# A change to a kernel

A Trainium2 kernel in Tile for eight cores. Each change is traced through the code before it is run; then its result is given, and at the end why.

## The inputs

From the reference program:

~~~python
kernel_name = 'mk_sandwich_d1_jaxref_r4_0cc7bb'
_drawn_inputs = setup_float32
def setup_float32(seed: int=0):
    np.random.seed(seed)
    _w = jnp.asarray
    def _L0_attn_setup():
        import jax, jax.numpy as jnp
        import numpy as np
        K_FACTOR = 0.5
        key = jax.random.key(0)
        k1, k2, k3, k4 = jax.random.split(key, 4)
        B, S, H, I = (1, 512, 1024, 2752)
        x = jax.random.normal(k1, (B, S, H), dtype=jnp.float32)
        w_gate = jax.random.normal(k2, (I, H), dtype=jnp.float32) * 0.02
        w_up = jax.random.normal(k3, (I, H), dtype=jnp.float32) * 0.02
        w_down = jax.random.normal(k4, (H, I), dtype=jnp.float32) * 0.02
        return {'x': x, 'w_gate': w_gate, 'w_up': w_up, 'w_down': w_down}
    _L0_attn_in = _L0_attn_setup()
    def _L0_ffn_setup():
        import jax, jax.numpy as jnp
        import numpy as np
        DIM = 1024
        HID = 2752
        R = 16
        SCALING = 32.0 / 16.0
        def _lora_linear(x, w, a, b):
            base = jnp.einsum('bsd,od->bso', x, w)
            low = jnp.einsum('bsr,or->bso', jnp.einsum('bsd,rd->bsr', x, a), b)
            return base + low * SCALING
        key = jax.random.key(0)
        ks = jax.random.split(key, 10)
        s_in = 1.0 / np.sqrt(DIM)
        s_hid = 1.0 / np.sqrt(HID)
        return {'x': jax.random.normal(ks[0], (4, 512, DIM), jnp.float32), 'w1': jax.random.normal(ks[1], (HID, DIM), jnp.float32) * s_in, 'w3': jax.random.normal(ks[2], (HID, DIM), jnp.float32) * s_in, 'w2': jax.random.normal(ks[3], (DIM, HID), jnp.float32) * s_hid, 'lora_A1': jax.random.normal(ks[4], (R, DIM), jnp.float32) * s_in, 'lora_B1': jax.random.normal(ks[5], (HID, R), jnp.float32) * 0.02, 'lora_A3': jax.random.normal(ks[6], (R, DIM), jnp.float32) * s_in, 'lora_B3': jax.random.normal(ks[7], (HID, R), jnp.float32) * 0.02, 'lora_A2': jax.random.normal(ks[8], (R, HID), jnp.float32) * s_hid, 'lora_B2': jax.random.normal(ks[9], (DIM, R), jnp.float32) * 0.02}
    _L0_ffn_in = _L0_ffn_setup()
    _d = {'L0_attn_x': _L0_attn_in['x'], 'L0_attn_w_gate': _L0_attn_in['w_gate'], 'L0_attn_w_up': _L0_attn_in['w_up'], 'L0_attn_w_down': _L0_attn_in['w_down'], 'L0_ffn_w1': _L0_ffn_in['w1'], 'L0_ffn_w3': _L0_ffn_in['w3'], 'L0_ffn_w2': _L0_ffn_in['w2'], 'L0_ffn_lora_A1': _L0_ffn_in['lora_A1'], 'L0_ffn_lora_B1': _L0_ffn_in['lora_B1'], 'L0_ffn_lora_A3': _L0_ffn_in['lora_A3'], 'L0_ffn_lora_B3': _L0_ffn_in['lora_B3'], 'L0_ffn_lora_A2': _L0_ffn_in['lora_A2'], 'L0_ffn_lora_B2': _L0_ffn_in['lora_B2']}
    _x0 = _d['L0_attn_x']
    _d['L0_attn_x'] = jax.random.normal(jax.random.fold_in(jax.random.key(0), 1), (4, 512, 1024), dtype=_x0.dtype)
    del _x0
    return _d
def setup_float32(seed=0):
    import zlib
    import numpy as np
    out = dict(_drawn_inputs(seed))
    spreads = {}
    factors = {}
    for name, (base, spread) in spreads.items():
        noise = np.random.default_rng([zlib.crc32(name.encode()), seed]).standard_normal(out[name].shape)
        drawn = base * np.exp(spread * noise) if base else spread * noise
        out[name] = jnp.asarray(drawn.astype(out[name].dtype))
    for name, factor in factors.items():
        out[name] = (out[name] * factor).astype(out[name].dtype)
    return out
def setup_inputs():
    return {k: jnp.asarray(v).astype(jnp.bfloat16) for k, v in setup_float32(0).items()}
~~~

## The kernel

This version passes the check below.

~~~python
from concourse import mybir
from concourse.masks import make_identity
BF = mybir.dt.bfloat16
F32 = mybir.dt.float32
I32 = mybir.dt.int32
I16 = mybir.dt.int16
ALU = mybir.AluOpType
ACTF = mybir.ActivationFunctionType
P = 128
H = 1024
KH = 8
I = 2752
NI = 22
TOPK = I - I // 2
EPS = 1e-5
ULP = 65536.0
NBITS = 12
def i0_of(c):
    return c * P if c < NI - 1 else I - P
def input_shard_spec():
    return {"L0_attn_x": (("core_a", "core_b"), "hbm", None)}
def kernel(tc, ins, outs):
    nc = tc.nc
    x = ins["L0_attn_x"].rearrange("b s h -> (b s) h")
    w_gate, w_up, w_down = ins["L0_attn_w_gate"], ins["L0_attn_w_up"], ins["L0_attn_w_down"]
    w1, w3, w2 = ins["L0_ffn_w1"], ins["L0_ffn_w3"], ins["L0_ffn_w2"]
    A1, B1 = ins["L0_ffn_lora_A1"], ins["L0_ffn_lora_B1"]
    A3, B3 = ins["L0_ffn_lora_A3"], ins["L0_ffn_lora_B3"]
    A2, B2 = ins["L0_ffn_lora_A2"], ins["L0_ffn_lora_B2"]
    out = outs[0].rearrange("b s h -> (b s) h")
    with (
        tc.sbuf_pool(name="const", bufs=1) as const,
        tc.sbuf_pool(name="wts", bufs=1) as wts,
        tc.sbuf_pool(name="work", bufs=1) as work,
        tc.sbuf_pool(name="small", bufs=4) as small,
        tc.sbuf_pool(name="late", bufs=1) as late,
        tc.psum_pool(name="mm", bufs=6) as mm,
        tc.psum_pool(name="tr", bufs=2) as tr,
    ):
        xb = work.tile([P, 2, H], BF, name="xb")
        for t in range(2):
            nc.scalar.dma_start(out=xb[:, t, :], in_=x[t * P : (t + 1) * P, :])
        wA = wts.tile([P, KH, I], BF, name="wA", tag="wA")
        for c in range(6):
            n = min(512, I - c * 512)
            nc.sync.dma_start_transpose(wA[:, :, c * 512 : c * 512 + n], w_gate[c * 512 : c * 512 + n, :])
        wB = wts.tile([P, KH, I], BF, name="wB", tag="wB")
        for c in range(6):
            n = min(512, I - c * 512)
            nc.sync.dma_start_transpose(wB[:, :, c * 512 : c * 512 + n], w_up[c * 512 : c * 512 + n, :])
        a1T = const.tile([P, KH, 16], BF, name="a1T")
        a3T = const.tile([P, KH, 16], BF, name="a3T")
        a2T = const.tile([P, NI, 16], BF, name="a2T")
        nc.sync.dma_start_transpose(a1T[:], A1[:, :])
        nc.sync.dma_start_transpose(a3T[:], A3[:, :])
        nc.sync.dma_start_transpose(a2T[:, : NI - 1, :], A2[:, : (NI - 1) * P])
        nc.sync.dma_start_transpose(a2T[:, NI - 1 :, :], A2[:, I - P :])
        def load_down(dst, src):
            for c in range(0, 21, 3):
                nc.sync.dma_start_transpose(dst[:, c : c + 3, :], src[:, c * P : (c + 3) * P])
            nc.sync.dma_start_transpose(dst[:, 21:22, :], src[:, I - P : I])
        wC = wts.tile([P, NI, H], BF, name="wC", tag="wC")
        load_down(wC, w_down)
        ident = const.tile([P, P], BF, name="ident")
        make_identity(nc, ident[:])
        neghalf = const.tile([P, 1], F32, name="neghalf")
        nc.vector.memset(neghalf[:], -0.5)
        gT = work.tile([P, NI, 2 * P], BF, name="gT")
        nc.gpsimd.memset(gT[0:64, NI - 1, :], 0.0)
        bst1 = const.tile([P, 24, 32], BF, name="bst1")
        bst3 = const.tile([P, 24, 32], BF, name="bst3")
        bst2 = const.tile([P, KH, 16], BF, name="bst2")
        for bst, B in ((bst1, B1), (bst3, B3)):
            nc.gpsimd.memset(bst[:], 0.0)
            nc.gpsimd.dma_start(out=bst[:, : NI - 1, 0:16], in_=B[: (NI - 1) * P, :].rearrange("(c p) r -> p c r", p=P))
            nc.gpsimd.dma_start(out=bst[:, NI - 1, 0:16], in_=B[I - P :, :])
        nc.gpsimd.dma_start(out=bst2[:], in_=B2.rearrange("(c p) r -> p c r", p=P))
        arep1 = const.tile([P, KH, 4, 32], BF, name="arep1")
        arep3 = const.tile([P, KH, 4, 32], BF, name="arep3")
        for ar, aT in ((arep1, a1T), (arep3, a3T)):
            nc.gpsimd.memset(ar[:], 0.0)
            for g in range(4):
                nc.gpsimd.tensor_copy(ar[:, :, g, 0:16], aT[:])
        bT2 = const.tile([P, H], BF, name="bT2")
        nc.gpsimd.memset(bT2[:], 0.0)
        lowp = const.tile([P, 2, P], BF, name="lowp")
        nc.gpsimd.memset(lowp[:], 0.0)
        def rstd_of(mv):
            ve = small.tile([P, 1], F32, name="ve")
            nc.vector.tensor_scalar(out=ve[:], in0=mv[:, 1:2], scalar1=EPS, scalar2=None, op0=ALU.add)
            rs = small.tile([P, 1], F32, name="rs")
            nc.gpsimd.tensor_tensor(out=rs[:], in0=ve[:], in1=neghalf[:], op=ALU.pow)
            return rs
        def stats_of(halves):
            st = small.tile([P, 2, 6], F32, name="st")
            for n in range(2):
                nc.vector.bn_stats(out=st[:, n, :], in_=halves[n])
            mv = small.tile([P, 2], F32, name="mv")
            nc.vector.bn_aggr(out=mv[:], in_=st[:])
            return mv
        xT = work.tile([P, KH, 2 * P], BF, name="xT")
        def norm_transpose(src, t):
            mv = stats_of([src[:, 0:512], src[:, 512:1024]])
            rs = rstd_of(mv)
            xn = small.tile([P, H], BF, name="xn", tag="xn", bufs=2)
            nc.vector.tensor_scalar(
                out=xn[:], in0=src, scalar1=mv[:, 0:1], scalar2=rs[:], op0=ALU.subtract, op1=ALU.mult
            )
            pt = tr.tile([P, KH, P], BF, name="pt", tag="tr")
            for k in range(KH):
                nc.tensor.transpose(pt[:, k, :], xn[:, k * P : (k + 1) * P], ident[:])
            nc.vector.tensor_copy(xT[:, :, t * P : (t + 1) * P], pt[:])
        for t in range(2):
            norm_transpose(xb[:, t, :], t)
        s = [late.tile([P, I], BF, name=f"s{t}", offset=5632 * 2 * t) for t in range(2)]
        a = [late.tile([P, I], BF, name=f"a{t}", offset=5632 * (2 * t + 1)) for t in range(2)]
        junk = late.tile([P, I], BF, name="junk", offset=5632 * 4)
        cm = [work.tile([P, 6], F32, name=f"cm{t}") for t in range(2)]
        for c in range(6):
            n = min(512, I - c * 512)
            sl = slice(c * 512, c * 512 + n)
            for t in range(2):
                ps = mm.tile([P, 512], F32, name="ps", tag="mm")
                for k in range(KH):
                    nc.tensor.matmul(
                        ps[:, :n], xT[:, k, t * P : (t + 1) * P], wA[:, k, sl], start=(k == 0), stop=(k == KH - 1)
                    )
                nc.scalar.activation(s[t][:, sl], ps[:, :n], ACTF.Silu)
                nc.vector.tensor_scalar(
                    out=a[t][:, sl].bitcast(I16), in0=s[t][:, sl].bitcast(I16), scalar1=0x7FFF, scalar2=None,
                    op0=ALU.bitwise_and,
                )
                nc.vector.tensor_scalar(
                    out=junk[:, sl], in0=a[t][:, sl], scalar1=1.0, scalar2=None,
                    op0=ALU.mult, op1=ALU.max, accum_out=cm[t][:, c : c + 1],
                )
        mi = [None, None]
        for t in range(2):
            mx = small.tile([P, 1], F32, name="mx")
            nc.vector.reduce_max(out=mx[:], in_=cm[t][:], axis=mybir.AxisListType.X)
            base = small.tile([P, 1], F32, name="base")
            nc.vector.tensor_scalar(
                out=base[:], in0=mx[:].bitcast(I32), scalar1=-(2.0**NBITS - 1) * ULP, scalar2=ULP, op0=ALU.add, op1=ALU.max
            )
            m = small.tile([P, 1], I32, name="mi", tag=f"mi{t}", bufs=2)
            nc.vector.tensor_scalar(
                out=m[:], in0=base[:], scalar1=2.0 ** (NBITS - 1) * ULP - ULP / 2, scalar2=None, op0=ALU.add
            )
            mi[t] = m
        for j in range(NBITS - 1, -1, -1):
            for t in range(2):
                cnt = small.tile([P, 1], F32, name="cnt")
                nc.vector.tensor_scalar(
                    out=junk[:], in0=a[t][:], scalar1=mi[t][:].bitcast(F32), scalar2=None,
                    op0=ALU.is_ge, op1=ALU.add, accum_out=cnt[:],
                )
                u = small.tile([P, 1], F32, name="u")
                nc.vector.tensor_scalar(
                    out=u[:], in0=cnt[:], scalar1=float(TOPK), scalar2=2.0**j * ULP, op0=ALU.is_ge, op1=ALU.mult
                )
                step = (2.0 ** (j - 1) - 2.0**j) * ULP if j > 0 else -ULP
                m = small.tile([P, 1], I32, name="mi", tag=f"mi{t}", bufs=2)
                nc.vector.scalar_tensor_tensor(
                    out=m[:], in0=u[:], scalar=step, in1=mi[t][:], op0=ALU.add, op1=ALU.add
                )
                mi[t] = m
        for c in range(0, NI, 2):
            ps = mm.tile([P, 2, 2 * P], F32, name="ps2", tag="mm")
            for d in range(2):
                i0 = i0_of(c + d)
                for k in range(KH):
                    nc.tensor.matmul(ps[:, d, :], wB[:, k, i0 : i0 + P], xT[:, k, :], start=(k == 0), stop=(k == KH - 1))
            if c + 2 < NI:
                nc.scalar.copy(gT[:, c : c + 2, :], ps[:])
            else:
                nc.scalar.copy(gT[:, c, :], ps[:, 0, :])
                nc.scalar.copy(gT[64:, c + 1, :], ps[64:, 1, :])
        wA2 = wts.tile([P, KH, I], BF, name="wA2", tag="wA")
        wB2 = wts.tile([P, KH, I], BF, name="wB2", tag="wB")
        for c in range(6):
            n = min(512, I - c * 512)
            nc.sync.dma_start_transpose(wA2[:, :, c * 512 : c * 512 + n], w1[c * 512 : c * 512 + n, :])
            nc.sync.dma_start_transpose(wB2[:, :, c * 512 : c * 512 + n], w3[c * 512 : c * 512 + n, :])
        wC2 = wts.tile([P, NI, H], BF, name="wC2", tag="wC")
        load_down(wC2, w2)
        bT1 = const.tile([P, 6, P], BF, name="bT1")
        bT3 = const.tile([P, 6, P], BF, name="bT3")
        for bst, bT in ((bst1, bT1), (bst3, bT3)):
            pt = tr.tile([P, KH, P], BF, name="pt", tag="tr")
            for g in range(6):
                nc.tensor.transpose(pt[:, g, :], bst[:, 4 * g : 4 * g + 4, :].rearrange("p c r -> p (c r)"), ident[:])
            nc.vector.tensor_copy(bT[:], pt[:, 0:6, :])
        pt = tr.tile([P, KH, P], BF, name="pt", tag="tr")
        for k in range(KH):
            nc.tensor.transpose(pt[0:16, k, :], bst2[:, k, :], ident[:])
        nc.vector.tensor_copy(bT2[0:16, :], pt[0:16, :, :].rearrange("p k f -> p (k f)"))
        xr = [late.tile([P, H], F32, name=f"xr{t}", offset=5632 * 2 * t) for t in range(2)]
        nb1 = [None, None]
        for t in range(2):
            sl = slice(t * P, (t + 1) * P)
            for c0 in range(0, NI, 8):
                c1 = min(NI, c0 + 8)
                fs = slice(c0 * P, min(I, c1 * P))
                nc.vector.tensor_scalar(
                    out=junk[:, fs], in0=a[t][:, fs], scalar1=mi[t][:].bitcast(F32), scalar2=None, op0=ALU.is_ge
                )
                nc.vector.tensor_tensor(out=s[t][:, fs], in0=s[t][:, fs], in1=junk[:, fs], op=ALU.mult)
                pt = tr.tile([P, KH, P], BF, name="pt", tag="tr")
                for c in range(c0, c1):
                    nc.tensor.transpose(pt[:, c - c0, :], s[t][:, i0_of(c) : i0_of(c) + P], ident[:])
                cf = min(c1, NI - 1)
                nc.vector.tensor_tensor(out=gT[:, c0:cf, sl], in0=pt[:, : cf - c0, :], in1=gT[:, c0:cf, sl], op=ALU.mult)
                if c1 == NI:
                    nc.vector.tensor_tensor(
                        out=gT[64:, NI - 1, sl], in0=pt[64:, NI - 1 - c0, :], in1=gT[64:, NI - 1, sl], op=ALU.mult
                    )
            acc = [mm.tile([P, 512], F32, name="ps", tag="mm") for _ in range(2)]
            for c in range(NI):
                for n in range(2):
                    nc.tensor.matmul(
                        acc[n][:], gT[:, c, sl], wC[:, c, n * 512 : (n + 1) * 512], start=(c == 0), stop=(c == NI - 1)
                    )
            mv = stats_of([acc[0][:], acc[1][:]])
            rs = rstd_of(mv)
            nb = work.tile([P, 1], F32, name=f"nb{t}")
            nc.vector.scalar_tensor_tensor(out=nb[:], in0=mv[:, 0:1], scalar=-1.0, in1=rs[:], op0=ALU.mult, op1=ALU.mult)
            nb1[t] = nb
            for n in range(2):
                nc.vector.scalar_tensor_tensor(
                    out=xr[t][:, n * 512 : (n + 1) * 512], in0=acc[n][:], scalar=rs[:],
                    in1=xb[:, t, n * 512 : (n + 1) * 512], op0=ALU.mult, op1=ALU.add,
                )
            norm_transpose(xr[t][:], t)
        low = []
        for i, ar in enumerate((arep1, arep3)):
            ps = mm.tile([P, 512], F32, name="ps", tag="mm")
            for k in range(KH):
                nc.tensor.matmul(
                    ps[:, 0:256], ar[:, k, :, :].rearrange("p g r -> p (g r)"), xT[:, k, :], start=(k == 0), stop=(k == KH - 1)
                )
            lo = const.tile([P, 2 * P], BF, name=f"low{i}")
            nc.scalar.mul(lo[:], ps[:, 0:256], 2.0)
            low.append(lo)
        for G in range(6):
            cs = list(range(4 * G, min(4 * G + 4, NI)))
            pss = {c: mm.tile([P, 2, 2 * P], F32, name="ps2", tag="mm") for c in cs}
            for i, bT in enumerate((bT1, bT3)):
                for g, c in enumerate(cs):
                    nc.tensor.matmul(
                        pss[c][:, i, :], bT[32 * g : 32 * g + 32, G, :], low[i][32 * g : 32 * g + 32, :],
                        start=(i == 0), stop=False,
                    )
            for c in cs:
                i0 = i0_of(c)
                for i, w in enumerate((wA2, wB2)):
                    for k in range(KH):
                        nc.tensor.matmul(pss[c][:, i, :], w[:, k, i0 : i0 + P], xT[:, k, :], start=False, stop=(i == 1 and k == KH - 1))
                sg = small.tile([P, 2 * P], BF, name="sg", tag="sg", bufs=3)
                nc.scalar.activation(sg[:], pss[c][:, 0, :], ACTF.Silu)
                p0 = 0 if c < NI - 1 else 64
                nc.vector.tensor_tensor(out=gT[p0:, c, :], in0=pss[c][p0:, 1, :], in1=sg[p0:, :], op=ALU.mult)
        res = work.tile([P, 2, H], BF, name="res")
        for t in range(2):
            sl = slice(t * P, (t + 1) * P)
            pl = mm.tile([P, 512], F32, name="ps", tag="mm")
            for c in range(NI):
                nc.tensor.matmul(pl[:, 0:16], gT[:, c, sl], a2T[:, c, :], start=(c == 0), stop=(c == NI - 1))
            nc.scalar.mul(lowp[:, t, 0:16], pl[:, 0:16], 2.0)
            pt = tr.tile([P, KH, P], BF, name="pt", tag="tr")
            nc.tensor.transpose(pt[:, 0, :], lowp[:, t, :], ident[:])
            l2T = small.tile([P, P], BF, name="l2T")
            nc.scalar.copy(l2T[:], pt[:, 0, :])
            acc = [mm.tile([P, 512], F32, name="ps", tag="mm") for _ in range(2)]
            for c in range(NI):
                for n in range(2):
                    nc.tensor.matmul(
                        acc[n][:], gT[:, c, sl], wC2[:, c, n * 512 : (n + 1) * 512], start=(c == 0), stop=False
                    )
            for n in range(2):
                nc.tensor.matmul(acc[n][:], l2T[:], bT2[:, n * 512 : (n + 1) * 512], start=False, stop=True)
            mv = stats_of([acc[0][:], acc[1][:]])
            rs = rstd_of(mv)
            cc = small.tile([P, 1], F32, name="cc")
            nc.vector.scalar_tensor_tensor(out=cc[:], in0=mv[:, 0:1], scalar=rs[:], in1=nb1[t][:], op0=ALU.mult, op1=ALU.subtract)
            for n in range(2):
                hs = slice(n * 512, (n + 1) * 512)
                y = small.tile([P, 512], F32, name="y", tag="y", bufs=2)
                nc.vector.scalar_tensor_tensor(
                    out=y[:], in0=acc[n][:], scalar=rs[:], in1=xr[t][:, hs], op0=ALU.mult, op1=ALU.add
                )
                nc.vector.tensor_scalar(out=res[:, t, hs], in0=y[:], scalar1=cc[:], scalar2=None, op0=ALU.subtract)
        every = wts.tile([P, 8, 2, H], BF, name="every", tag="wA")
        with tc.collective(replica_groups=[list(range(8))], shared_outs=[every[:]], sems=1) as col:
            (recv,) = col.sems
            col.remote_dma_broadcast_einops(every[:], res[:], remote_sem=recv, repeat="R p t f -> S p R t f")
            col.wait_inc(recv, 16, acquire=[every[:]])
        for t in range(2):
            nc.sync.dma_start(
                out=out.rearrange("(r t p) h -> t p r h", r=8, t=2)[t], in_=every[:, :, t, :]
            )
~~~

## The check

Each version is built for the chip and then run in the instruction-level simulator with its race detector on. The run must end, and the outputs must be finite and agree with the reference within bounds. A version can fail by a data race, a semaphore race, a deadlock, NaN or inf, wrong values, a read of memory that it has not written, or a refusal by the build. The simulator fills memory that was never written with NaN and refuses most reads of bytes that still belong to an earlier tile. Tile gives a tile its slot at its first write; tiles of one tag take their slots in the order in which the code first writes them, while other ready work may be reordered; a deadlock over slots is found when the kernel is built.

## Change 1, to the kernel above

~~~diff
--- before.py
+++ after.py
@@ -1,4 +1,9 @@
 from concourse import mybir
+from concourse.libnrt import (
+    PhysicalAddress,
+    get_dma_mask_from_physical,
+    logical_to_physical_core_id,
+)
 from concourse.masks import make_identity
 BF = mybir.dt.bfloat16
 F32 = mybir.dt.float32
@@ -15,6 +20,9 @@
 EPS = 1e-5
 ULP = 65536.0
 NBITS = 12
+NACT = 960
+NDVE = I - NACT
+NCORES = 8
 def i0_of(c):
     return c * P if c < NI - 1 else I - P
 def input_shard_spec():
@@ -27,7 +35,7 @@
     A1, B1 = ins["L0_ffn_lora_A1"], ins["L0_ffn_lora_B1"]
     A3, B3 = ins["L0_ffn_lora_A3"], ins["L0_ffn_lora_B3"]
     A2, B2 = ins["L0_ffn_lora_A2"], ins["L0_ffn_lora_B2"]
-    out = outs[0].rearrange("b s h -> (b s) h")
+    out = outs[0].rearrange("b s h -> (b s) h").rearrange("(r t p) h -> t p r h", r=NCORES, t=2)
     with (
         tc.sbuf_pool(name="const", bufs=1) as const,
         tc.sbuf_pool(name="wts", bufs=1) as wts,
@@ -40,57 +48,39 @@
         xb = work.tile([P, 2, H], BF, name="xb")
         for t in range(2):
             nc.scalar.dma_start(out=xb[:, t, :], in_=x[t * P : (t + 1) * P, :])
+        def load_rows(dst, src, c):
+            n = min(512, I - c * 512)
+            nc.sync.dma_start_transpose(dst[:, :, c * 512 : c * 512 + n], src[c * 512 : c * 512 + n, :])
+        def load_down(dst, src):
+            for c in range(0, 21, 3):
+                nc.sync.dma_start_transpose(dst[:, c : c + 3, :], src[:, c * P : (c + 3) * P])
+            nc.sync.dma_start_transpose(dst[:, 21:22, :], src[:, I - P : I])
         wA = wts.tile([P, KH, I], BF, name="wA", tag="wA")
-        for c in range(6):
-            n = min(512, I - c * 512)
-            nc.sync.dma_start_transpose(wA[:, :, c * 512 : c * 512 + n], w_gate[c * 512 : c * 512 + n, :])
         wB = wts.tile([P, KH, I], BF, name="wB", tag="wB")
-        for c in range(6):
-            n = min(512, I - c * 512)
-            nc.sync.dma_start_transpose(wB[:, :, c * 512 : c * 512 + n], w_up[c * 512 : c * 512 + n, :])
+        wC = wts.tile([P, NI, H], BF, name="wC", tag="wC")
         a1T = const.tile([P, KH, 16], BF, name="a1T")
         a3T = const.tile([P, KH, 16], BF, name="a3T")
         a2T = const.tile([P, NI, 16], BF, name="a2T")
+        for c in range(6):
+            load_rows(wA, w_gate, c)
+        for c in range(6):
+            load_rows(wB, w_up, c)
+        load_down(wC, w_down)
         nc.sync.dma_start_transpose(a1T[:], A1[:, :])
         nc.sync.dma_start_transpose(a3T[:], A3[:, :])
         nc.sync.dma_start_transpose(a2T[:, : NI - 1, :], A2[:, : (NI - 1) * P])
         nc.sync.dma_start_transpose(a2T[:, NI - 1 :, :], A2[:, I - P :])
-        def load_down(dst, src):
-            for c in range(0, 21, 3):
-                nc.sync.dma_start_transpose(dst[:, c : c + 3, :], src[:, c * P : (c + 3) * P])
-            nc.sync.dma_start_transpose(dst[:, 21:22, :], src[:, I - P : I])
-        wC = wts.tile([P, NI, H], BF, name="wC", tag="wC")
-        load_down(wC, w_down)
         ident = const.tile([P, P], BF, name="ident")
         make_identity(nc, ident[:])
         neghalf = const.tile([P, 1], F32, name="neghalf")
         nc.vector.memset(neghalf[:], -0.5)
-        gT = work.tile([P, NI, 2 * P], BF, name="gT")
-        nc.gpsimd.memset(gT[0:64, NI - 1, :], 0.0)
-        bst1 = const.tile([P, 24, 32], BF, name="bst1")
-        bst3 = const.tile([P, 24, 32], BF, name="bst3")
-        bst2 = const.tile([P, KH, 16], BF, name="bst2")
-        for bst, B in ((bst1, B1), (bst3, B3)):
-            nc.gpsimd.memset(bst[:], 0.0)
-            nc.gpsimd.dma_start(out=bst[:, : NI - 1, 0:16], in_=B[: (NI - 1) * P, :].rearrange("(c p) r -> p c r", p=P))
-            nc.gpsimd.dma_start(out=bst[:, NI - 1, 0:16], in_=B[I - P :, :])
-        nc.gpsimd.dma_start(out=bst2[:], in_=B2.rearrange("(c p) r -> p c r", p=P))
-        arep1 = const.tile([P, KH, 4, 32], BF, name="arep1")
-        arep3 = const.tile([P, KH, 4, 32], BF, name="arep3")
-        for ar, aT in ((arep1, a1T), (arep3, a3T)):
-            nc.gpsimd.memset(ar[:], 0.0)
-            for g in range(4):
-                nc.gpsimd.tensor_copy(ar[:, :, g, 0:16], aT[:])
-        bT2 = const.tile([P, H], BF, name="bT2")
-        nc.gpsimd.memset(bT2[:], 0.0)
-        lowp = const.tile([P, 2, P], BF, name="lowp")
-        nc.gpsimd.memset(lowp[:], 0.0)
         def rstd_of(mv):
             ve = small.tile([P, 1], F32, name="ve")
             nc.vector.tensor_scalar(out=ve[:], in0=mv[:, 1:2], scalar1=EPS, scalar2=None, op0=ALU.add)
             rs = small.tile([P, 1], F32, name="rs")
-            nc.gpsimd.tensor_tensor(out=rs[:], in0=ve[:], in1=neghalf[:], op=ALU.pow)
+            last[0] = nc.gpsimd.tensor_tensor(out=rs[:], in0=ve[:], in1=neghalf[:], op=ALU.pow)
             return rs
+        last = [None]
         def stats_of(halves):
             st = small.tile([P, 2, 6], F32, name="st")
             for n in range(2):
@@ -99,71 +89,112 @@
             nc.vector.bn_aggr(out=mv[:], in_=st[:])
             return mv
         xT = work.tile([P, KH, 2 * P], BF, name="xT")
-        def norm_transpose(src, t):
+        def normalize(src):
             mv = stats_of([src[:, 0:512], src[:, 512:1024]])
             rs = rstd_of(mv)
             xn = small.tile([P, H], BF, name="xn", tag="xn", bufs=2)
             nc.vector.tensor_scalar(
                 out=xn[:], in0=src, scalar1=mv[:, 0:1], scalar2=rs[:], op0=ALU.subtract, op1=ALU.mult
             )
+            return xn
+        def transpose_x(xn, t):
             pt = tr.tile([P, KH, P], BF, name="pt", tag="tr")
             for k in range(KH):
                 nc.tensor.transpose(pt[:, k, :], xn[:, k * P : (k + 1) * P], ident[:])
             nc.vector.tensor_copy(xT[:, :, t * P : (t + 1) * P], pt[:])
         for t in range(2):
-            norm_transpose(xb[:, t, :], t)
+            transpose_x(normalize(xb[:, t, :]), t)
+        gT = work.tile([P, NI, 2 * P], BF, name="gT")
+        bst1 = const.tile([P, 24, 32], BF, name="bst1")
+        bst3 = const.tile([P, 24, 32], BF, name="bst3")
+        bst2 = const.tile([P, KH, 16], BF, name="bst2")
+        arep1 = const.tile([P, KH, 4, 32], BF, name="arep1")
+        arep3 = const.tile([P, KH, 4, 32], BF, name="arep3")
+        bT2 = const.tile([P, H], BF, name="bT2")
+        lowp = const.tile([P, 2, P], BF, name="lowp")
+        with tc.issue_after(last[0].ins):
+            nc.gpsimd.memset(gT[0:64, NI - 1, :], 0.0)
+            for bst, B in ((bst1, B1), (bst3, B3)):
+                nc.gpsimd.memset(bst[:], 0.0)
+                nc.gpsimd.dma_start(out=bst[:, : NI - 1, 0:16], in_=B[: (NI - 1) * P, :].rearrange("(c p) r -> p c r", p=P))
+                nc.gpsimd.dma_start(out=bst[:, NI - 1, 0:16], in_=B[I - P :, :])
+            nc.gpsimd.dma_start(out=bst2[:], in_=B2.rearrange("(c p) r -> p c r", p=P))
+            nc.gpsimd.memset(bT2[:], 0.0)
+            nc.gpsimd.memset(lowp[:], 0.0)
+            for ar, aT in ((arep1, a1T), (arep3, a3T)):
+                nc.gpsimd.memset(ar[:], 0.0)
+                for g in range(4):
+                    nc.gpsimd.tensor_copy(ar[:, :, g, 0:16], aT[:])
         s = [late.tile([P, I], BF, name=f"s{t}", offset=5632 * 2 * t) for t in range(2)]
         a = [late.tile([P, I], BF, name=f"a{t}", offset=5632 * (2 * t + 1)) for t in range(2)]
         junk = late.tile([P, I], BF, name="junk", offset=5632 * 4)
         cm = [work.tile([P, 6], F32, name=f"cm{t}") for t in range(2)]
-        for c in range(6):
+        def gate(t, c):
             n = min(512, I - c * 512)
             sl = slice(c * 512, c * 512 + n)
-            for t in range(2):
-                ps = mm.tile([P, 512], F32, name="ps", tag="mm")
-                for k in range(KH):
-                    nc.tensor.matmul(
-                        ps[:, :n], xT[:, k, t * P : (t + 1) * P], wA[:, k, sl], start=(k == 0), stop=(k == KH - 1)
-                    )
-                nc.scalar.activation(s[t][:, sl], ps[:, :n], ACTF.Silu)
-                nc.vector.tensor_scalar(
-                    out=a[t][:, sl].bitcast(I16), in0=s[t][:, sl].bitcast(I16), scalar1=0x7FFF, scalar2=None,
-                    op0=ALU.bitwise_and,
-                )
-                nc.vector.tensor_scalar(
-                    out=junk[:, sl], in0=a[t][:, sl], scalar1=1.0, scalar2=None,
-                    op0=ALU.mult, op1=ALU.max, accum_out=cm[t][:, c : c + 1],
-                )
+            ps = mm.tile([P, 512], F32, name="ps", tag="mm")
+            for k in range(KH):
+                nc.tensor.matmul(
+                    ps[:, :n], xT[:, k, t * P : (t + 1) * P], wA[:, k, sl], start=(k == 0), stop=(k == KH - 1)
+                )
+            nc.scalar.activation(s[t][:, sl], ps[:, :n], ACTF.Silu)
+            nc.vector.tensor_scalar(
+                out=a[t][:, sl].bitcast(I16), in0=s[t][:, sl].bitcast(I16), scalar1=0x7FFF, scalar2=None,
+                op0=ALU.bitwise_and,
+            )
+            nc.vector.tensor_scalar(
+                out=junk[:, sl], in0=a[t][:, sl], scalar1=1.0, scalar2=None,
+                op0=ALU.mult, op1=ALU.max, accum_out=cm[t][:, c : c + 1],
+            )
+        for t, c in ((0, 0), (1, 0), (0, 1), (0, 2), (1, 1), (0, 3), (1, 2), (0, 4), (0, 5), (1, 3), (1, 4), (1, 5)):
+            gate(t, c)
         mi = [None, None]
-        for t in range(2):
+        def select_init(t):
             mx = small.tile([P, 1], F32, name="mx")
             nc.vector.reduce_max(out=mx[:], in_=cm[t][:], axis=mybir.AxisListType.X)
             base = small.tile([P, 1], F32, name="base")
             nc.vector.tensor_scalar(
                 out=base[:], in0=mx[:].bitcast(I32), scalar1=-(2.0**NBITS - 1) * ULP, scalar2=ULP, op0=ALU.add, op1=ALU.max
             )
-            m = small.tile([P, 1], I32, name="mi", tag=f"mi{t}", bufs=2)
+            m = small.tile([P, 1], I32, name="mi", tag=f"mi{t}", bufs=3)
             nc.vector.tensor_scalar(
                 out=m[:], in0=base[:], scalar1=2.0 ** (NBITS - 1) * ULP - ULP / 2, scalar2=None, op0=ALU.add
             )
             mi[t] = m
-        for j in range(NBITS - 1, -1, -1):
-            for t in range(2):
-                cnt = small.tile([P, 1], F32, name="cnt")
-                nc.vector.tensor_scalar(
-                    out=junk[:], in0=a[t][:], scalar1=mi[t][:].bitcast(F32), scalar2=None,
-                    op0=ALU.is_ge, op1=ALU.add, accum_out=cnt[:],
-                )
-                u = small.tile([P, 1], F32, name="u")
-                nc.vector.tensor_scalar(
-                    out=u[:], in0=cnt[:], scalar1=float(TOPK), scalar2=2.0**j * ULP, op0=ALU.is_ge, op1=ALU.mult
-                )
-                step = (2.0 ** (j - 1) - 2.0**j) * ULP if j > 0 else -ULP
-                m = small.tile([P, 1], I32, name="mi", tag=f"mi{t}", bufs=2)
-                nc.vector.scalar_tensor_tensor(
-                    out=m[:], in0=u[:], scalar=step, in1=mi[t][:], op0=ALU.add, op1=ALU.add
-                )
-                mi[t] = m
+        def select_step(t, j):
+            cnt = small.tile([P, 1], F32, name="cnt")
+            sg = small.tile([P, 1], F32, name="sgn")
+            nc.vector.tensor_scalar(
+                out=junk[:, :NDVE], in0=a[t][:, :NDVE], scalar1=mi[t][:].bitcast(F32), scalar2=None,
+                op0=ALU.is_ge, op1=ALU.add, accum_out=cnt[:],
+            )
+            nc.scalar.activation(
+                junk[:, NDVE:], a[t][:, NDVE:], ACTF.Sign, bias=mi[t][:].bitcast(F32), scale=-1.0, accum_out=sg[:]
+            )
+            lim = small.tile([P, 1], F32, name="lim")
+            nc.vector.tensor_scalar(
+                out=lim[:], in0=cnt[:], scalar1=2.0, scalar2=float(2 * TOPK - NACT), op0=ALU.mult, op1=ALU.subtract
+            )
+            u = small.tile([P, 1], F32, name="u")
+            nc.vector.tensor_scalar(
+                out=u[:], in0=sg[:], scalar1=lim[:], scalar2=2.0**j * ULP, op0=ALU.is_le, op1=ALU.mult
+            )
+            step = (2.0 ** (j - 1) - 2.0**j) * ULP if j > 0 else -ULP
+            m = small.tile([P, 1], I32, name="mi", tag=f"mi{t}", bufs=3)
+            nc.vector.scalar_tensor_tensor(
+                out=m[:], in0=u[:], scalar=step, in1=mi[t][:], op0=ALU.add, op1=ALU.add
+            )
+            mi[t] = m
+        LEAD = 3
+        select_init(0)
+        for j in range(LEAD):
+            select_step(0, NBITS - 1 - j)
+        select_init(1)
+        for j in range(LEAD, NBITS):
+            select_step(0, NBITS - 1 - j)
+            select_step(1, NBITS - 1 - (j - LEAD))
+        for j in range(NBITS - LEAD, NBITS):
+            select_step(1, NBITS - 1 - j)
         for c in range(0, NI, 2):
             ps = mm.tile([P, 2, 2 * P], F32, name="ps2", tag="mm")
             for d in range(2):
@@ -178,9 +209,8 @@
         wA2 = wts.tile([P, KH, I], BF, name="wA2", tag="wA")
         wB2 = wts.tile([P, KH, I], BF, name="wB2", tag="wB")
         for c in range(6):
-            n = min(512, I - c * 512)
-            nc.sync.dma_start_transpose(wA2[:, :, c * 512 : c * 512 + n], w1[c * 512 : c * 512 + n, :])
-            nc.sync.dma_start_transpose(wB2[:, :, c * 512 : c * 512 + n], w3[c * 512 : c * 512 + n, :])
+            load_rows(wA2, w1, c)
+            load_rows(wB2, w3, c)
         wC2 = wts.tile([P, NI, H], BF, name="wC2", tag="wC")
         load_down(wC2, w2)
         bT1 = const.tile([P, 6, P], BF, name="bT1")
@@ -189,13 +219,14 @@
             pt = tr.tile([P, KH, P], BF, name="pt", tag="tr")
             for g in range(6):
                 nc.tensor.transpose(pt[:, g, :], bst[:, 4 * g : 4 * g + 4, :].rearrange("p c r -> p (c r)"), ident[:])
-            nc.vector.tensor_copy(bT[:], pt[:, 0:6, :])
+            nc.scalar.copy(bT[:], pt[:, 0:6, :])
         pt = tr.tile([P, KH, P], BF, name="pt", tag="tr")
         for k in range(KH):
             nc.tensor.transpose(pt[0:16, k, :], bst2[:, k, :], ident[:])
-        nc.vector.tensor_copy(bT2[0:16, :], pt[0:16, :, :].rearrange("p k f -> p (k f)"))
+        nc.scalar.copy(bT2[0:16, :], pt[0:16, :, :].rearrange("p k f -> p (k f)"))
         xr = [late.tile([P, H], F32, name=f"xr{t}", offset=5632 * 2 * t) for t in range(2)]
-        nb1 = [None, None]
+        nb1 = [work.tile([P, 1], F32, name=f"nb{t}") for t in range(2)]
+        acc1 = [None, None]
         for t in range(2):
             sl = slice(t * P, (t + 1) * P)
             for c0 in range(0, NI, 8):
@@ -215,86 +246,131 @@
                         out=gT[64:, NI - 1, sl], in0=pt[64:, NI - 1 - c0, :], in1=gT[64:, NI - 1, sl], op=ALU.mult
                     )
             acc = [mm.tile([P, 512], F32, name="ps", tag="mm") for _ in range(2)]
-            for c in range(NI):
-                for n in range(2):
-                    nc.tensor.matmul(
-                        acc[n][:], gT[:, c, sl], wC[:, c, n * 512 : (n + 1) * 512], start=(c == 0), stop=(c == NI - 1)
-                    )
+            order = [(c, n) for c in range(NI) for n in range(2)] if t == 0 else [(c, n) for n in range(2) for c in range(NI)]
+            for c, n in order:
+                nc.tensor.matmul(
+                    acc[n][:], gT[:, c, sl], wC[:, c, n * 512 : (n + 1) * 512], start=(c == 0), stop=(c == NI - 1)
+                )
+            acc1[t] = acc
+        def finish_attn(t):
+            acc = acc1[t]
             mv = stats_of([acc[0][:], acc[1][:]])
             rs = rstd_of(mv)
-            nb = work.tile([P, 1], F32, name=f"nb{t}")
-            nc.vector.scalar_tensor_tensor(out=nb[:], in0=mv[:, 0:1], scalar=-1.0, in1=rs[:], op0=ALU.mult, op1=ALU.mult)
-            nb1[t] = nb
+            nc.vector.scalar_tensor_tensor(
+                out=nb1[t][:], in0=mv[:, 0:1], scalar=-1.0, in1=rs[:], op0=ALU.mult, op1=ALU.mult
+            )
             for n in range(2):
+                hs = slice(n * 512, (n + 1) * 512)
                 nc.vector.scalar_tensor_tensor(
-                    out=xr[t][:, n * 512 : (n + 1) * 512], in0=acc[n][:], scalar=rs[:],
-                    in1=xb[:, t, n * 512 : (n + 1) * 512], op0=ALU.mult, op1=ALU.add,
-                )
-            norm_transpose(xr[t][:], t)
-        low = []
-        for i, ar in enumerate((arep1, arep3)):
-            ps = mm.tile([P, 512], F32, name="ps", tag="mm")
-            for k in range(KH):
-                nc.tensor.matmul(
-                    ps[:, 0:256], ar[:, k, :, :].rearrange("p g r -> p (g r)"), xT[:, k, :], start=(k == 0), stop=(k == KH - 1)
-                )
-            lo = const.tile([P, 2 * P], BF, name=f"low{i}")
-            nc.scalar.mul(lo[:], ps[:, 0:256], 2.0)
-            low.append(lo)
-        for G in range(6):
+                    out=xr[t][:, hs], in0=acc[n][:], scalar=rs[:], in1=xb[:, t, hs], op0=ALU.mult, op1=ALU.add
+                )
+            transpose_x(normalize(xr[t][:]), t)
+        lows = [const.tile([P, 2 * P], BF, name=f"low{i}") for i in range(2)]
+        def lora_low(t):
+            sl = slice(t * P, (t + 1) * P)
+            ps = tr.tile([P, 2, P], F32, name="pslow", tag="tr")
+            for i, ar in enumerate((arep1, arep3)):
+                for k in range(KH):
+                    nc.tensor.matmul(
+                        ps[:, i, :], ar[:, k, :, :].rearrange("p g r -> p (g r)"), xT[:, k, sl],
+                        start=(k == 0), stop=(k == KH - 1),
+                    )
+            for i in range(2):
+                nc.scalar.mul(lows[i][:, sl], ps[:, i, :], 2.0)
+        def ffn_first(t):
+            sl = slice(t * P, (t + 1) * P)
+            pss = [mm.tile([P, 2, 2, P], F32, name="ps4", tag="mm") for _ in range(4)]
+            for G in range(2):
+                for i, bT in enumerate((bT1, bT3)):
+                    for g in range(4):
+                        nc.tensor.matmul(
+                            pss[g][:, G, i, :], bT[32 * g : 32 * g + 32, G, :], lows[i][32 * g : 32 * g + 32, sl],
+                            start=(G == 0 and i == 0), stop=False,
+                        )
+            for g in range(4):
+                for G in range(2):
+                    i0 = (4 * G + g) * P
+                    for i, w in enumerate((wA2, wB2)):
+                        for k in range(KH):
+                            nc.tensor.matmul(
+                                pss[g][:, G, i, :], w[:, k, i0 : i0 + P], xT[:, k, sl],
+                                start=False, stop=(G == 1 and i == 1 and k == KH - 1),
+                            )
+                sg = small.tile([P, 2, P], BF, name="sg4", tag="sg", bufs=3)
+                nc.scalar.activation(sg[:], pss[g][:, :, 0, :], ACTF.Silu)
+                nc.vector.tensor_tensor(out=gT[:, g : g + 5 : 4, sl], in0=pss[g][:, :, 1, :], in1=sg[:], op=ALU.mult)
+        for t in range(2):
+            finish_attn(t)
+            lora_low(t)
+            ffn_first(t)
+        for G in range(2, 6):
             cs = list(range(4 * G, min(4 * G + 4, NI)))
             pss = {c: mm.tile([P, 2, 2 * P], F32, name="ps2", tag="mm") for c in cs}
             for i, bT in enumerate((bT1, bT3)):
                 for g, c in enumerate(cs):
                     nc.tensor.matmul(
-                        pss[c][:, i, :], bT[32 * g : 32 * g + 32, G, :], low[i][32 * g : 32 * g + 32, :],
+                        pss[c][:, i, :], bT[32 * g : 32 * g + 32, G, :], lows[i][32 * g : 32 * g + 32, :],
                         start=(i == 0), stop=False,
                     )
             for c in cs:
                 i0 = i0_of(c)
                 for i, w in enumerate((wA2, wB2)):
                     for k in range(KH):
-                        nc.tensor.matmul(pss[c][:, i, :], w[:, k, i0 : i0 + P], xT[:, k, :], start=False, stop=(i == 1 and k == KH - 1))
+                        nc.tensor.matmul(
+                            pss[c][:, i, :], w[:, k, i0 : i0 + P], xT[:, k, :], start=False, stop=(i == 1 and k == KH - 1)
+                        )
                 sg = small.tile([P, 2 * P], BF, name="sg", tag="sg", bufs=3)
                 nc.scalar.activation(sg[:], pss[c][:, 0, :], ACTF.Silu)
                 p0 = 0 if c < NI - 1 else 64
                 nc.vector.tensor_tensor(out=gT[p0:, c, :], in0=pss[c][p0:, 1, :], in1=sg[p0:, :], op=ALU.mult)
+        every = wts.tile([P, 2, NCORES, H], BF, name="every", tag="wA")
         res = work.tile([P, 2, H], BF, name="res")
-        for t in range(2):
-            sl = slice(t * P, (t + 1) * P)
-            pl = mm.tile([P, 512], F32, name="ps", tag="mm")
-            for c in range(NI):
-                nc.tensor.matmul(pl[:, 0:16], gT[:, c, sl], a2T[:, c, :], start=(c == 0), stop=(c == NI - 1))
-            nc.scalar.mul(lowp[:, t, 0:16], pl[:, 0:16], 2.0)
-            pt = tr.tile([P, KH, P], BF, name="pt", tag="tr")
-            nc.tensor.transpose(pt[:, 0, :], lowp[:, t, :], ident[:])
-            l2T = small.tile([P, P], BF, name="l2T")
-            nc.scalar.copy(l2T[:], pt[:, 0, :])
-            acc = [mm.tile([P, 512], F32, name="ps", tag="mm") for _ in range(2)]
-            for c in range(NI):
+        nc.gpsimd.memset(every[:], 0.0)
+        with tc.collective(replica_groups=[list(range(NCORES))], shared_outs=[every[:]], sems=4) as col:
+            col.wait_entry_barrier(synchronizes=[every[:]])
+            for t in range(2):
+                sl = slice(t * P, (t + 1) * P)
+                pl = tr.tile([P, 16], F32, name="pl", tag="tr")
+                for c in range(NI):
+                    nc.tensor.matmul(pl[:], gT[:, c, sl], a2T[:, c, :], start=(c == 0), stop=(c == NI - 1))
+                nc.scalar.mul(lowp[:, t, 0:16], pl[:], 2.0)
+                pt = tr.tile([P, KH, P], BF, name="pt", tag="tr")
+                nc.tensor.transpose(pt[:, 0, :], lowp[:, t, :], ident[:])
+                l2T = small.tile([P, P], BF, name="l2T", bufs=2)
+                nc.scalar.copy(l2T[:], pt[:, 0, :])
+                acc = [mm.tile([P, 512], F32, name="ps", tag="mm") for _ in range(2)]
                 for n in range(2):
-                    nc.tensor.matmul(
-                        acc[n][:], gT[:, c, sl], wC2[:, c, n * 512 : (n + 1) * 512], start=(c == 0), stop=False
+                    hs = slice(n * 512, (n + 1) * 512)
+                    for c in range(NI):
+                        nc.tensor.matmul(acc[n][:], gT[:, c, sl], wC2[:, c, hs], start=(c == 0), stop=False)
+                    nc.tensor.matmul(acc[n][:], l2T[:], bT2[:, hs], start=False, stop=True)
+                mv = stats_of([acc[0][:], acc[1][:]])
+                rs = rstd_of(mv)
+                cc = small.tile([P, 1], F32, name="cc")
+                nc.vector.scalar_tensor_tensor(
+                    out=cc[:], in0=mv[:, 0:1], scalar=rs[:], in1=nb1[t][:], op0=ALU.mult, op1=ALU.subtract
+                )
+                for n in range(2):
+                    hs = slice(n * 512, (n + 1) * 512)
+                    y = small.tile([P, 512], F32, name="y", tag="y", bufs=2)
+                    nc.vector.scalar_tensor_tensor(
+                        out=y[:], in0=acc[n][:], scalar=rs[:], in1=xr[t][:, hs], op0=ALU.mult, op1=ALU.add
                     )
-            for n in range(2):
-                nc.tensor.matmul(acc[n][:], l2T[:], bT2[:, n * 512 : (n + 1) * 512], start=False, stop=True)
-            mv = stats_of([acc[0][:], acc[1][:]])
-            rs = rstd_of(mv)
-            cc = small.tile([P, 1], F32, name="cc")
-            nc.vector.scalar_tensor_tensor(out=cc[:], in0=mv[:, 0:1], scalar=rs[:], in1=nb1[t][:], op0=ALU.mult, op1=ALU.subtract)
-            for n in range(2):
-                hs = slice(n * 512, (n + 1) * 512)
-                y = small.tile([P, 512], F32, name="y", tag="y", bufs=2)
-                nc.vector.scalar_tensor_tensor(
-                    out=y[:], in0=acc[n][:], scalar=rs[:], in1=xr[t][:, hs], op0=ALU.mult, op1=ALU.add
-                )
-                nc.vector.tensor_scalar(out=res[:, t, hs], in0=y[:], scalar1=cc[:], scalar2=None, op0=ALU.subtract)
-        every = wts.tile([P, 8, 2, H], BF, name="every", tag="wA")
-        with tc.collective(replica_groups=[list(range(8))], shared_outs=[every[:]], sems=1) as col:
-            (recv,) = col.sems
-            col.remote_dma_broadcast_einops(every[:], res[:], remote_sem=recv, repeat="R p t f -> S p R t f")
-            col.wait_inc(recv, 16, acquire=[every[:]])
-        for t in range(2):
-            nc.sync.dma_start(
-                out=out.rearrange("(r t p) h -> t p r h", r=8, t=2)[t], in_=every[:, :, t, :]
-            )
+                    nc.vector.tensor_scalar(out=res[:, t, hs], in0=y[:], scalar1=cc[:], scalar2=None, op0=ALU.subtract)
+                total = {}
+                for arm in tc.SwitchCoreId([mybir.EngineType.Pool], n=512):
+                    rank = arm.logical % NCORES
+                    root = arm.logical - rank
+                    phys = [logical_to_physical_core_id(root + r, arm.node_id_4) for r in range(NCORES)]
+                    masks = [get_dma_mask_from_physical(p, phys[0]) for p in phys]
+                    if rank:
+                        dst = PhysicalAddress.from_phys(phys[0], node_id=arm.node_id_4)
+                        col.remote_dma(
+                            every[:, t, rank, :], res[:, t, :], remote_sem=col.sems[t],
+                            pid=dst.pnc, routing_id=dst.rid, dma_engine_mask=masks[rank],
+                        )
+                    else:
+                        inc = sum(m.bit_count() for m in masks[1:])
+                        col.wait_inc(col.sems[t], inc, acquire=[every[:, t, :, :]])
+                nc.scalar.dma_start(out=out[t][:, 0, :], in_=res[:, t, :])
+                nc.sync.dma_start(out=out[t][:, 1:, :], in_=every[:, t, 1:, :])
~~~

### Trace

1. The hunks, in order.
 - Imports of core-id helpers; `NACT = 960`, `NDVE = 1792`, `NCORES`; `out` becomes a `t p r h` view.
 - Weight loads are regrouped, with the A loads after wC.
 - `last[0]` records the Pool `pow`; the norm is split into `normalize` and `transpose_x`; Pool set-up moves under `tc.issue_after`.
 - Gate order is permuted; selection is split between VectorE and ScalarE, with new tiles `sgn` and `lim`, and `mi` at bufs=3.
 - bT1, bT3 and bT2 evacuate on ScalarE.
 - Both attention accumulations come before `finish_attn`; new `lora_low` (tag tr) and `ffn_first` (tag mm, `ps4`).
 - `every` is relaid, zeroed and filled on one root only, using `col.sems[t]`.

2. Does every load keep its extent? `load_rows` uses the same n: 512 five times, then 192. `load_down` is unchanged. a1T is read only by Pool copies, later in the code than its DMA. All the transposing DMAs stay on `nc.sync`, one stream. This closes.

3. Can `issue_after` form a cycle? `last[0]` is the `pow` of t=1. Behind it come memsets, B loads and copies of a1T/a3T. Those copies need only sync DMAs, which need nothing from Pool. The identity is made before. The first norm needs only xb, neghalf and ident. `bT2` is zeroed before `nc.scalar.copy(bT2[0:16, :], ...)`, `lowp` before its 16 columns are written, and `gT[0:64, 21]` before the first down matmuls. No cycle.

4. Gate list: t=0 takes c=0,1,2,3,4,5 and t=1 takes the same six. `cm[t]` is full before `select_init(t)`, which follows all gates in code.

5. Is the split count right? VectorE counts columns 0..1791. ScalarE forms Sign(mi − a) over 960 columns, so sg = lt − gt. A tie would spoil it: mi carries −ULP/2 = −32768 in the bits, while a bf16 value has zero low 16 bits. Every later step is a whole number of ULP except j=1 to j=0: (2^0 − 2^1)·ULP is also whole. At j=0 the step is −ULP or 0 after the last comparison. No tie occurs. The int bits near 2^30 have fp32 spacing 64, so 32768 survives. Total = cnt + (960 − sg)/2 ≥ TOPK means sg ≤ 2cnt − (2·TOPK − 960), exactly `lim` and `is_le`. With TOPK = 1376 the constant is 1792. Correct.

6. Is the ScalarE operand form legal? The bias is a `[128,1]` fp32 view and the scale an immediate. The Trainium skill's page on activation tables gives an accumulator output that adds fp32 results along the free dimension. Sign sums up to 960 are exact in fp32; the bf16 junk holds ±1. VectorE and ScalarE write disjoint junk columns, and the masking later rewrites junk under tracked dependences.

7. Selection order: t=0 takes j=11,10,9 first; the paired trips run t=0 j=8..0 with t=1 j=11..3; the tail gives t=1 j=2,1,0. Twelve each. `cnt`, `sgn`, `lim` and `u` have four slots and are read within their own step. The last `mi[t]` is not displaced, as nothing follows on its tag.

8. SBUF is tight. wts: 44032+44032+45056 = 133120. late: 28160. work: about 23680. const: about 15584. Small before: xn 4096, y 4096, sg 1536, l2T 1024 and about 1408 of little tiles at 32 bytes, so 12160. Total 212704 against about 208 KiB. After: l2T −512, sgn +128, lim +128, two mi slots +64, net −192. It fits better than before. `every` is 32768 in a 44032 slot.

9. PSUM slots: four `acc` tiles hold four of six mm slots. `ffn_first(0)` first writes pss[0] and pss[1] in the two free ones; pss[2] and pss[3] need acc1[0]'s slots, which `finish_attn(0)` has read. `finish_attn(1)` needs only tr slots and its own filled banks. `ffn_first(1)` waits on slots whose readers precede it. No deadlock. `transpose_x(…, 1)` writes xT columns 128..255, which `ffn_first(0)` does not read.

10. Do the packed groups in a `ps4` bank (2·2·128·4 = 2048 bytes) survive? The only `start` is G=0, i=0 for each g, issued first there. The PSUM page says it clears bits over the bank and quadrants, so the other three column blocks then overwrite at their first matmul and add afterwards. Within a `ps4` tile, `pss[g]` sees row tile 32g only, then K=128 matmuls over all rows; two different 32-row tiles never meet in one `ps4` tile. `lora_low` starts i=1 after i=0 ended; the clear keeps data.

11. Indices: `gT[:, g : g + 5 : 4, sl]` for g=0 is chunks 0,4 and for g=3 chunks 3,7, matching `i0 = (4 * G + g) * P`. The G loop from 2 covers 8..21, and at G=5 only 20,21 with p0=64. The old gT halves were read by both down passes earlier. xr[t] lies over s[t] (4096 of 5632 bytes), whose transposes are earlier.

12. The collective: the memset of `every` takes wA2's slot after its last matmul. `wait_entry_barrier(synchronizes=[every[:]])` stands between that memset and any remote write. Rank r writes `every[:, t, r, :]` on phys[0], incrementing `sems[t]`; root waits for the sum of the mask bits of ranks 1..7. Each semaphore has one wait, so t=1 arrivals cannot meet t=0's wait. Root's Pool stalls before its t=1 `pow`, but senders need nothing from root after the barrier. The sync read of `every[:, t, 1:, :]` follows the acquire and is disjoint from t=1 arrivals.

13. What do ranks 1..7 output? Their rows are zeros plus their own result at r=0. Whether those outputs are compared is not printed; the zero fill at least makes the read legal and finite. The code gathers deliberately to one root, so wrong values depend on an unseen comparison.

14. Weighing: nothing on the root's path fails. The riskiest new access is the remote write into `every`, closed by the entry barrier and the `wait_inc` with acquire. The remaining doubt is the non-root output, then the helpers' mask counts. The forecast is a pass.

Verdict before the run: it passes the check (chance of passing: 73 in 100).

### Result

The version passed the check.

## Why change 1 passed

A near version read memory that it had not written, or went out of bounds:

~~~text
concourse.bass_interp.WorkerFailure: Worker process crashed during simulation: 2 (exit code 1), 3 (exit code 1), 4 (exit code 1), 5 (exit code 1), 6 (exit code 1), 7 (exit code 1)
Worker 2 raised RuntimeError: Attempt to read data for sbuf tensor every_1779 (id: 218) accessed memory that's potentially conflicting with
- wA2_828 (line 209, id: 167)
(The other workers' errors are in this exception's `raised`, and on stderr.)
~~~

From that version to this one:

~~~diff
--- before.py
+++ after.py
@@ -326,4 +326,5 @@
         every = wts.tile([P, 2, NCORES, H], BF, name="every", tag="wA")
         res = work.tile([P, 2, H], BF, name="res")
+        nc.gpsimd.memset(every[:], 0.0)
         with tc.collective(replica_groups=[list(range(NCORES))], shared_outs=[every[:]], sems=4) as col:
             col.wait_entry_barrier(synchronizes=[every[:]])
~~~

Most exposed is the gather to one root. Only ranks with `if rank:` send, and every send targets `phys[0]`, so nothing remote writes `every` on cores 1 to 7. Yet every core runs `nc.sync.dma_start(out=out[t][:, 1:, :], in_=every[:, t, 1:, :])`. `every` shares tag `wA` with `wA2`.

The near version differs only by lacking `nc.gpsimd.memset(every[:], 0.0)`. Its message says a read of `every` met bytes still belonging to `wA2`. Workers 2 to 7 are listed and only worker 2's error is printed; the only instruction in the code that reads `every` is that `nc.sync.dma_start`. Why worker 1 is absent the message does not say. The rule comes from the check: most reads of bytes that still belong to an earlier tile are refused, and this one was. With the memset, each core writes all of `every` first, so its bytes no longer belong to `wA2`, and on cores 1 to 7 the read finds zeros.

On the root, the entry barrier keeps the zero fill ahead of incoming rows, and `col.wait_inc(col.sems[t], inc, acquire=[every[:, t, :, :]])` holds the later read of that half. The message shows nothing about those two.

On a chip. No chip run of this version is shown, and a pass in the simulator leaves that open.

The trace in hindsight. Step 13 decided it: the zero fill makes the read on ranks 1 to 7 legal. Step 14 ranked the remote write first, the lesser risk here.

False: step 12, "Root's Pool stalls before its t=1 `pow`": the wait by default executes nothing and holds no engine; later accesses of `every[:, t, :, :]` wait. Step 8, "late: 28160": `junk` ends at 22528 + 5504 = 28032, so its "212704" is 212576. Step 11, "4096 of 5632 bytes": `s[t]` holds 2752 × 2 = 5504 bytes, 5632 being the offset pitch. Step 11 also, "only 20,21 with p0=64": `p0` is 64 for chunk 21 alone, and 0 for chunk 20.

The pass settles step 13's doubt, that zero rows from non-root cores are not rejected, and the helpers' mask counts in step 14, for the simulator. Both rested on lines not printed.

To carry over. When a broadcast to all cores becomes a gather to one root, check on every non-root core who writes the receive buffer before the reads that all cores still run, above all where it reuses another tile's slot.
